# A change to a kernel

A Trainium2 kernel in Tile for eight cores. Each change is traced through the code before it is run; then its result is given, and at the end why.

## The inputs

From the reference program:

~~~python
kernel_name = 'mk_perceiver_d1_seqx_r4_82156e'
~~~

The reference program's inputs, by name, type and shape, before any split over the cores:

~~~text
x: bfloat16 [64, 32, 256]
ctx_1024: bfloat16 [64, 257, 256]
L0_xattn_Wk: bfloat16 [256, 256]
L0_xattn_Wv: bfloat16 [256, 256]
L0_xattn_bv: bfloat16 [256]
L0_xattn_Wq: bfloat16 [256, 256]
L0_xattn_bq: bfloat16 [256]
L0_xattn_Wo: bfloat16 [256, 256]
L0_xattn_bo: bfloat16 [256]
L0_attn_w_qkv: bfloat16 [256, 3072]
L0_attn_w_gate: bfloat16 [256, 1024]
L0_attn_w_out: bfloat16 [1024, 256]
L0_ffn_gate_w: bfloat16 [8, 256]
L0_ffn_w1: bfloat16 [8, 1024, 256]
L0_ffn_w2: bfloat16 [8, 256, 1024]
L0_ffn_w3: bfloat16 [8, 1024, 256]
~~~

## The kernel

This version passes the check below.

~~~python
import numpy as np
import ml_dtypes
from concourse import bass, mybir
from concourse.libnrt import PhysicalAddress
from concourse.replica_groups import get_dma_mask_from_physical, logical_to_physical_core_id
BF = mybir.dt.bfloat16
F32 = mybir.dt.float32
U32 = mybir.dt.uint32
I32 = mybir.dt.int32
ACT = mybir.ActivationFunctionType
OP = mybir.AluOpType
AX = mybir.AxisListType
GROUPS = [list(range(8))]
ALL = ("core_a", "core_b", "hbm")
EPS = 1e-5
CAP = 128
def input_shard_spec():
    return {
        "x": (ALL, None, None),
        "ctx_1024": (ALL, None, None),
    }
def _constants():
    p = np.arange(128)
    eye = (p[:, None] == p[None, :])
    batch_of = (p[:, None] // 32 == np.arange(4)[None, :])
    causal = (p[:, None] // 32 == p[None, :] // 32) & (p[:, None] <= p[None, :])
    before = p[:, None] < p[None, :]
    slots = np.broadcast_to(np.arange(1, 2 * CAP + 1)[None, :], (128, 2 * CAP))
    experts = np.broadcast_to(np.arange(8)[None, :], (128, 8))
    early = np.concatenate([eye, batch_of], axis=1)
    late = np.concatenate([causal, before, np.ones((128, 128)), slots, experts], axis=1)
    return early.astype(ml_dtypes.bfloat16), late.astype(ml_dtypes.bfloat16)
def kernel(tc, ins, outs):
    nc = tc.nc
    pe, dve, act, pool = nc.tensor, nc.vector, nc.scalar, nc.gpsimd
    out = outs[0]
    early_np, late_np = _constants()
    early_d = nc.inline_tensor(early_np, name="early_consts")
    late_d = nc.inline_tensor(late_np, name="late_consts")
    with tc.sbuf_pool(name="sb", bufs=1) as sb, \
            tc.sbuf_pool(name="wk", bufs=2) as wk, \
            tc.psum_pool(name="ps", bufs=7) as ps, \
            tc.psum_pool(name="pf", bufs=1) as pf, \
            tc.manual_schedule(engines={mybir.EngineType.PE, mybir.EngineType.Activation, mybir.EngineType.DVE}):
        def bank(name):
            return ps.tile([128, 512], F32, name=name, tag="mm")
        def tbank(name):
            return bank(name)[:].bitcast(BF)
        early = sb.tile([128, 132], BF, name="early")
        late = sb.tile([128, 3 * 128 + 2 * CAP + 8], BF, name="late")
        xin = sb.tile([128, 2, 256], BF, name="xin")
        wq = sb.tile([128, 2, 256], BF, name="wq")
        wk_ = sb.tile([128, 2, 256], BF, name="wkx")
        wv = sb.tile([128, 2, 256], BF, name="wv")
        wo = sb.tile([128, 2, 256], BF, name="wo")
        rows = sb.tile([1, 3, 256], BF, name="rows")
        ctx = [sb.tile([128, 4, 2, 256], BF, name=f"ctx{t}") for t in range(2)]
        cl = [sb.tile([4, 256], BF, name=f"cl{t}") for t in range(2)]
        gw = sb.tile([8, 256], BF, name="gw")
        wqkv = [sb.tile([128, 2, 1024], BF, name=f"wqkv{c}") for c in range(3)]
        wgate = sb.tile([128, 2, 1024], BF, name="wgate")
        wout = sb.tile([128, 8, 256], BF, name="wout")
        w1 = sb.tile([128, 8, 256], BF, name="w1")
        w3 = sb.tile([128, 8, 256], BF, name="w3")
        w2 = sb.tile([128, 2, 1024], BF, name="w2")
        def two(ap):
            return ap.rearrange("(a p) d -> p a d", p=128)
        ld = nc.sync.dma_start
        def load_ctx(b, q):
            q(out=ctx[b // 4][:, b % 4], in_=ins["ctx_1024"][b, 0:256, :].rearrange("(k p) d -> p k d", p=128))
        warm = sb.tile([128, 512], BF, name="warm")
        dve.memset(warm[:], 0.0)
        sc = act.dma_start
        ld(out=xin[:], in_=two(ins["x"][:].rearrange("b t d -> (b t) d")))
        sc(out=early[:], in_=early_d[:])
        load_ctx(0, ld)
        load_ctx(1, sc)
        ld(out=wq[:], in_=two(ins["L0_xattn_Wq"][:]))
        sc(out=wk_[:], in_=two(ins["L0_xattn_Wk"][:]))
        load_ctx(2, ld)
        load_ctx(3, sc)
        start_exp = sb.tile([128, 1], BF, name="start_exp")
        act.activation(start_exp[:], warm[:, 0:1], ACT.Exp)
        for j, nm in enumerate(("bq", "bv", "bo")):
            ld(out=rows[:, j, :], in_=ins["L0_xattn_" + nm][:].unsqueeze(0))
        for t in range(2):
            pool.dma_start(out=cl[t][:], in_=ins["ctx_1024"][4 * t:4 * t + 4, 256, :])
        ld(out=wo[:], in_=two(ins["L0_xattn_Wo"][:]))
        ld(out=wv[:], in_=two(ins["L0_xattn_Wv"][:]))
        ld(out=gw[:], in_=ins["L0_ffn_gate_w"][:])
        for b in range(4, 8):
            load_ctx(b, ld)
        for c in range(2):
            ld(out=wqkv[c][:], in_=two(ins["L0_attn_w_qkv"][:, 1024 * c:1024 * c + 1024]))
        ld(out=wqkv[2][:], in_=two(ins["L0_attn_w_qkv"][:, 2048:3072]))
        ld(out=wgate[:], in_=two(ins["L0_attn_w_gate"][:]))
        ld(out=late[:], in_=late_d[:])
        ld(out=wout[:], in_=two(ins["L0_attn_w_out"][:]))
        def load_expert(e, dsts):
            for dst, nm in zip(dsts, ("L0_ffn_w1", "L0_ffn_w3", "L0_ffn_w2")):
                ld(out=dst, in_=ins[nm][bass.ds(e, 1)].rearrange("o (a p) d -> p (o a) d", p=128))
        load_expert(nc.sync.partition_id(), (w1[:], w3[:], w2[:]))
        ident = early[:, 0:128]
        batch_of = early[:, 128:132]
        causal = late[:, 0:128]
        before = late[:, 128:256]
        ones = late[:, 256:384]
        slots = late[:, 384:384 + 2 * CAP]
        experts = late[:, 384 + 2 * CAP:]
        causal4 = causal.unsqueeze(1).to_broadcast([128, 4, 128])
        one_row = sb.tile([1, 128], BF, name="one_row")
        dve.memset(one_row[:], 1.0)
        neg_half = sb.tile([128, 1], F32, name="neg_half")
        dve.memset(neg_half[:], -0.5)
        vv = sb.tile([128, 2, 16, 65], BF, name="vv")
        dve.memset(vv[:, :, :, 64:65], 1.0)
        everys = [sb.tile([128, 8, 2, 128], BF, name=f"every{dh}") for dh in range(2)]
        identf = sb.tile([128, 128], F32, name="identf")
        filler = pf.tile([128, 512], F32, name="filler")
        def keep_warm(n):
            for i in range(n):
                pe.matmul(filler[:, 0:256], warm[:, 0:128], warm[:, 0:256], start=True, stop=True)
        def stats(src, tag):
            mv = sb.tile([128, 2], F32, name=f"mv_{tag}")
            rs = sb.tile([128, 1], F32, name=f"rs_{tag}")
            st = sb.tile([128, 6], F32, name=f"st_{tag}")
            dve.bn_stats(st[:], src)
            dve.bn_aggr(mv[:], st[:])
            dve.tensor_scalar(rs[:], mv[:, 1:2], EPS, None, op0=OP.add)
            pool.tensor_tensor(rs[:], rs[:], neg_half[:], op=OP.pow)
            return mv, rs
        def normalize(dst, src, mv, rs):
            dve.tensor_scalar(dst, src, mv[:, 0:1], rs[:], op0=OP.subtract, op1=OP.mult)
        def transpose_tok(src, dst, tag, copy):
            tb = tbank(f"tb_{tag}")
            for h in range(2):
                pe.transpose(tb[:, h * 128:h * 128 + 128], src[:, h * 128:h * 128 + 128], ident)
            copy(dst, tb[:, 0:256].rearrange("p (h t) -> p h t", h=2))
        amat = sb.tile([128, 2, 256], BF, name="amat")
        mmat = sb.tile([128, 2, 256], BF, name="mmat")
        woT = sb.tile([128, 2, 256], BF, name="woT")
        qb = sb.tile([128, 2], F32, name="qb")
        crow = sb.tile([1, 256], BF, name="crow")
        cb = sb.tile([128, 256], BF, name="cb")
        cols = sb.tile([128, 4], BF, name="cols")
        xc = sb.tile([128, 2, 256], F32, name="xc")
        x1 = sb.tile([128, 2, 256], F32, name="x1")
        x2 = sb.tile([128, 2, 256], F32, name="x2")
        ctxT = [sb.tile([128, 2, 4, 257], BF, name=f"ctxT{t}") for t in range(2)]
        xnT = [sb.tile([128, 2, 128], BF, name=f"xnT{t}") for t in range(2)]
        qT = [sb.tile([128, 2, 128], BF, name=f"qT{t}") for t in range(2)]
        pr = [sb.tile([128, 257], BF, name=f"pr{t}") for t in range(2)]
        pl = [sb.tile([128, 4], BF, name=f"pl{t}") for t in range(2)]
        sm = [sb.tile([128, 1], F32, name=f"sm{t}") for t in range(2)]
        rc = [sb.tile([128, 1], F32, name=f"rc{t}") for t in range(2)]
        pT = [sb.tile([128, 2, 128], BF, name=f"pT{t}") for t in range(2)]
        plT = [sb.tile([4, 128], BF, name=f"plT{t}") for t in range(2)]
        oT = [sb.tile([128, 2, 128], BF, name=f"oT{t}") for t in range(2)]
        def fold_qk():
            amat_ps = bank("amat_ps")
            for dh in range(2):
                for eh in range(2):
                    pe.matmul(amat_ps[:, dh * 256:dh * 256 + 256], wq[:, eh, dh * 128:dh * 128 + 128], wk_[:, eh, :], start=(eh == 0), stop=(eh == 1))
            act.copy(amat[:], amat_ps[:].rearrange("p (a d) -> p a d", a=2))
        def bias_cols(j):
            col_ps = bank(f"col_ps{j}")
            for eh in range(2):
                pe.matmul(col_ps[:, eh:eh + 1], rows[0:1, j, eh * 128:eh * 128 + 128], one_row[0:1, 0:1], start=True, stop=True)
            act.copy(cols[:, 2 * j:2 * j + 2], col_ps[:, 0:2])
        def fold_bq():
            qb_ps = bank("qb_ps")
            for dh in range(2):
                for eh in range(2):
                    pe.matmul(qb_ps[:, dh:dh + 1], wk_[:, eh, dh * 128:dh * 128 + 128], cols[:, eh:eh + 1], start=(eh == 0), stop=(eh == 1))
            act.copy(qb[:], qb_ps[:, 0:2])
        def transpose_wo():
            tb = tbank("woT")
            for eh in range(2):
                for fh in range(2):
                    pe.transpose(tb[:, eh * 256 + fh * 128:eh * 256 + fh * 128 + 128], wo[:, fh, eh * 128:eh * 128 + 128], ident)
            dve.tensor_copy(woT[:], tb[:, 0:512].rearrange("p (a d) -> p a d", a=2))
        def fold_vo():
            mmat_ps = bank("mmat_ps")
            for dh in range(2):
                for eh in range(2):
                    pe.matmul(mmat_ps[:, dh * 256:dh * 256 + 256], wv[:, eh, dh * 128:dh * 128 + 128], woT[:, eh, :], start=(eh == 0), stop=(eh == 1))
            act.copy(mmat[:], mmat_ps[:].rearrange("p (a d) -> p a d", a=2))
        def fold_bias():
            crow_ps = bank("crow_ps")
            for eh in range(2):
                pe.matmul(crow_ps[0:1, 0:256], cols[:, 2 + eh:3 + eh], woT[:, eh, :], start=(eh == 0), stop=False)
            pe.matmul(crow_ps[0:1, 0:256], one_row[0:1, 0:1], rows[0:1, 2, :], start=False, stop=True)
            act.copy(crow[:], crow_ps[0:1, 0:256])
        def bias_rows():
            cb_ps = bank("cb_ps")
            pe.matmul(cb_ps[:, 0:256], one_row[0:1, :], crow[:], start=True, stop=True)
            act.copy(cb[:], cb_ps[:, 0:256])
            for t in range(2):
                pool.tensor_tensor(xc[:, t], xin[:, t], cb[:], op=OP.add)
        def queries(t):
            q_ps = bank(f"q_ps{t}")
            for oh in range(2):
                for dh in range(2):
                    pe.matmul(q_ps[:, oh * 128:oh * 128 + 128], amat[:, dh, oh * 128:oh * 128 + 128], xnT[t][:, dh, :], start=(dh == 0), stop=(dh == 1))
            for oh in range(2):
                dve.tensor_scalar(qT[t][:, oh, :], q_ps[:, oh * 128:oh * 128 + 128], qb[:, oh:oh + 1], 1.0 / 16.0, op0=OP.add, op1=OP.mult)
        def last_keys():
            tb = tbank("clT")
            for t in range(2):
                for dh in range(2):
                    pe.transpose(tb[:, (t * 2 + dh) * 4:(t * 2 + dh) * 4 + 4], cl[t][:, dh * 128:dh * 128 + 128], ident[0:4, 0:4])
            for t in range(2):
                act.copy(ctxT[t][:, :, :, 256], tb[:, t * 8:t * 8 + 8].rearrange("p (h b) -> p h b", h=2))
        def context(t, b, eng):
            tb = tbank(f"ctxT{t}{b}")
            tv = tb[:, 0:512].rearrange("p (h k) -> p h k", h=2)
            for kt in range(2):
                for dh in range(2):
                    pe.transpose(tv[:, dh, kt * 128:kt * 128 + 128], ctx[t][:, b, kt, dh * 128:dh * 128 + 128], ident)
            eng(ctxT[t][:, :, b, 0:256], tv)
        def softmax(t):
            sp = bank(f"s_ps{t}")
            for b in range(4):
                for dh in range(2):
                    pe.matmul(sp[32 * b:32 * b + 32, 0:257], qT[t][:, dh, 32 * b:32 * b + 32], ctxT[t][:, dh, b, :], start=(dh == 0), stop=(dh == 1), tile_position=(0, 32 * b))
            nm = wk.tile([128, 1], F32, name=f"nm{t}", tag=f"nm{t}")
            dve.tensor_reduce(nm[:], sp[:, 0:257], axis=AX.X, op=OP.max, negate=True)
            act.activation(pr[t][:], sp[:, 0:257], ACT.Exp, bias=nm[:], scale=1.0, accum_out=sm[t][:])
        def last_probs(t):
            dve.tensor_tensor(pl[t][:], batch_of, pr[t][:, 256:257].to_broadcast([128, 4]), op=OP.mult)
            dve.reciprocal(rc[t][:], sm[t][:])
        def probs(t):
            tb = tbank(f"pT{t}")
            for kt in range(2):
                pe.transpose(tb[:, kt * 128:kt * 128 + 128], pr[t][:, kt * 128:kt * 128 + 128], ident)
            pe.transpose(tb[0:4, 256:384], pl[t][:], ident)
            dve.tensor_copy(pT[t][:], tb[:, 0:256].rearrange("p (k t) -> p k t", k=2))
            act.copy(plT[t][:], tb[0:4, 256:384])
        def gather(t):
            o_ps = bank(f"o_ps{t}")
            for dh in range(2):
                pe.matmul(o_ps[:, dh * 128:dh * 128 + 128], cl[t][:, dh * 128:dh * 128 + 128], plT[t][:], start=True, stop=False, skip_group_check=True)
                for b in range(4):
                    for kt in range(2):
                        pe.matmul(o_ps[:, dh * 128 + 32 * b:dh * 128 + 32 * b + 32], ctx[t][:, b, kt, dh * 128:dh * 128 + 128], pT[t][:, kt, 32 * b:32 * b + 32], start=False, stop=(kt == 1), skip_group_check=True)
            act.copy(oT[t][:], o_ps[:, 0:256].rearrange("p (h t) -> p h t", h=2))
        def project(t):
            a_ps = bank(f"a_ps{t}")
            for dh in range(2):
                pe.matmul(a_ps[:, 0:256], oT[t][:, dh, :], mmat[:, dh, :], start=(dh == 0), stop=(dh == 1))
            dve.scalar_tensor_tensor(x1[:, t], a_ps[:, 0:256], rc[t][:], xc[:, t], op0=OP.mult, op1=OP.add)
        gg = sb.tile([128, 2, 16, 64], BF, name="gg")
        xbT = [sb.tile([128, 2, 128], BF, name=f"xbT{t}") for t in range(2)]
        qk = [sb.tile([128, 8, 2, 128], BF, name=f"qk{t}") for t in range(2)]
        og = [sb.tile([128, 16, 64], BF, name=f"og{t}") for t in range(2)]
        ogT = [sb.tile([128, 8, 128], BF, name=f"ogT{t}") for t in range(2)]
        ams = {}
        exs = {}
        atss = {}
        def features(t, j2):
            f_ps = bank(f"f_ps{t}{j2}")
            for ji in range(2):
                j = 2 * j2 + ji
                for s in range(2):
                    for dh in range(2):
                        pe.matmul(f_ps[:, (2 * ji + s) * 128:(2 * ji + s) * 128 + 128], wqkv[s][:, dh, j * 128:j * 128 + 128], xbT[t][:, dh, :], start=(dh == 0), stop=(dh == 1))
            ex = wk.tile([128, 512], BF, name=f"ex{t}{j2}", tag="ex", bufs=4)
            act.activation(ex[:], f_ps[:], ACT.Exp)
            exs[t, j2] = ex, f_ps
        def clamp(t, j2, eng):
            ex, f_ps = exs[t, j2]
            eng.tensor_scalar(ex[:], ex[:], 1.0, None, op0=OP.min)
        def elu(t, j2):
            ex, f_ps = exs[t, j2]
            dve.scalar_tensor_tensor(qk[t][:, 2 * j2:2 * j2 + 2].rearrange("p j s t -> p (j s t)"), f_ps[:], 1.0, ex[:], op0=OP.add, op1=OP.max)
        def values(t, c):
            v_ps = bank(f"v_ps{t}{c}")
            for dh in range(2):
                pe.matmul(v_ps[:], xbT[t][:, dh, :], wqkv[2][:, dh, 512 * c:512 * c + 512], start=(dh == 0), stop=(dh == 1))
            act.copy(vv[:, t, 8 * c:8 * c + 8, 0:64], v_ps[:].rearrange("p (h d) -> p h d", h=8))
        def gates(t, c):
            g_ps = bank(f"g_ps{t}{c}")
            for dh in range(2):
                pe.matmul(g_ps[:], xbT[t][:, dh, :], wgate[:, dh, 512 * c:512 * c + 512], start=(dh == 0), stop=(dh == 1))
            act.activation(gg[:, t, 8 * c:8 * c + 8, :], g_ps[:].rearrange("p (h d) -> p h d", h=8), ACT.Tanh, scale=0.5)
        def scores(t, g):
            ats = [bank(f"at_ps{t}{g}{q}") for q in range(2)]
            for q in range(2):
                for i in range(4):
                    j = 4 * g + i
                    pe.matmul(ats[q][:, i * 128:i * 128 + 128], qk[t][64 * q:64 * q + 64, j, 1, :], qk[t][64 * q:64 * q + 64, j, 0, :], start=True, stop=True)
            atss[t, g] = ats
        def mask_scores(t, g):
            for q in range(2):
                am = wk.tile([128, 4, 128], BF, name=f"am{t}{g}{q}", tag=f"am{q}", bufs=2)
                dve.tensor_tensor(am[:], atss[t, g][q][:].rearrange("p (h t) -> p h t", h=4), causal4, op=OP.mult)
                ams[t, g, q] = am
        def mix(t, g):
            ogv = og[t][:].rearrange("p (g i q) d -> p g q i d", g=2, q=2)
            ggv = gg[:, t].rearrange("p (g i q) d -> p g q i d", g=2, q=2)
            nvs = []
            for q in range(2):
                n_ps = bank(f"n_ps{t}{g}{q}")
                nv = n_ps[:, 0:260].rearrange("p (h d) -> p h d", h=4)
                for i in range(4):
                    pe.matmul(nv[:, i, :], ams[t, g, q][:, i, :], vv[:, t, 8 * g + 2 * i + q, :], start=True, stop=True)
                nvs.append(nv)
            for q in range(2):
                nv = nvs[q]
                dn = wk.tile([128, 4], F32, name=f"dn{t}{g}{q}", tag="dn")
                dve.tensor_scalar(dn[:], nv[:, :, 64], 2.0, 2e-6, op0=OP.mult, op1=OP.add)
                og1 = wk.tile([128, 4, 64], BF, name=f"og1{t}{g}{q}", tag="og1")
                dve.scalar_tensor_tensor(og1[:], ggv[:, g, q], 1.0, nv[:, :, 0:64], op0=OP.add, op1=OP.mult)
                rd = wk.tile([128, 4], F32, name=f"rd{t}{g}{q}", tag="rd")
                dve.reciprocal(rd[:], dn[:])
                eng = dve if (t, g, q) == (1, 1, 1) else pool
                eng.tensor_tensor(ogv[:, g, q], og1[:], rd[:].unsqueeze(2).to_broadcast([128, 4, 64]), op=OP.mult)
        def flip(t, half):
            ogf = og[t][:].rearrange("p h d -> p (h d)")
            tb = tbank(f"ogT{t}{half}")
            for kt in range(4):
                pe.transpose(tb[:, kt * 128:kt * 128 + 128], ogf[:, (4 * half + kt) * 128:(4 * half + kt) * 128 + 128], ident)
            act.copy(ogT[t][:, 4 * half:4 * half + 4], tb[:, 0:512].rearrange("p (k t) -> p k t", k=4))
        y_ps = {}
        def output(t, half):
            if half == 0:
                y_ps[t] = bank(f"y_ps{t}")
            for kt in range(4 * half, 4 * half + 4):
                pe.matmul(y_ps[t][:, 0:256], ogT[t][:, kt, :], wout[:, kt, :], start=(kt == 0), stop=(kt == 7))
        def residual(t):
            dve.tensor_tensor(x2[:, t], x1[:, t], y_ps[t][:, 0:256], op=OP.add)
        gcT = sb.tile([128, 2, 8], F32, name="gcT")
        gcen = sb.tile([8, 256], F32, name="gcen")
        def centre_router():
            gsum = sb.tile([8, 1], F32, name="gsum")
            dve.tensor_reduce(gsum[:], gw[:], axis=AX.X, op=OP.add)
            dve.tensor_scalar(gsum[:], gsum[:], 1.0 / 256.0, None, op0=OP.mult)
            dve.tensor_scalar(gcen[:], gw[:], gsum[:], None, op0=OP.subtract)
        woutT = sb.tile([128, 2, 8, 128], BF, name="woutT")
        gch = sb.tile([128, 2, 16], BF, name="gch")
        wog = sb.tile([128, 2, 8, 8], BF, name="wog")
        wogf = sb.tile([128, 8, 8], F32, name="wogf")
        x1T = [sb.tile([128, 2, 128], F32, name=f"x1T{t}") for t in range(2)]
        def router_weights():
            g_ps = bank("gcT_ps")
            for dh in range(2):
                pe.transpose(g_ps[:, dh * 8:dh * 8 + 8], gcen[:, dh * 128:dh * 128 + 128], identf[0:8, 0:8])
            act.copy(gcT[:], g_ps[:, 0:16].rearrange("p (h e) -> p h e", h=2))
            dve.tensor_copy(gch[:, :, 0:8], gcT[:])
            dve.tensor_tensor(gch[:, :, 8:16], gcT[:], gch[:, :, 0:8], op=OP.subtract)
        def flip_wout(dh, eng):
            tb = tbank("woutT")
            for kt in range(8):
                pe.transpose(tb[:, kt * 128:kt * 128 + 128], wout[:, kt, dh * 128:dh * 128 + 128], ident)
            eng(woutT[:, dh], tb[:].rearrange("p (a b) -> p a b", a=8))
        def fold_router():
            r_ps = bank("wog_ps")
            rv = r_ps[:, 0:128].rearrange("p (k e) -> p k e", k=8)
            for kt in range(8):
                for dh in range(2):
                    pe.matmul(rv[:, kt, :], woutT[:, dh, kt, :], gch[:, dh, :], start=(dh == 0), stop=(dh == 1))
            act.copy(wogf[:], rv[:, :, 8:16])
            dve.tensor_tensor(wogf[:], wogf[:], rv[:, :, 0:8], op=OP.add)
            dve.tensor_copy(wog[:, 0], wogf[:])
            dve.tensor_tensor(wog[:, 1], wogf[:], wog[:, 0], op=OP.subtract)
        def flip_x1(t):
            xt_ps = bank(f"xt_ps{t}")
            for h in range(2):
                pe.transpose(xt_ps[:, h * 128:h * 128 + 128], x1[:, t, h * 128:h * 128 + 128], identf[:])
            act.copy(x1T[t][:], xt_ps[:, 0:256].rearrange("p (k t) -> p k t", k=2))
        m8 = sb.tile([128, 2, 8], F32, name="m8")
        i8 = sb.tile([128, 2, 8], U32, name="i8")
        oh = sb.tile([128, 2, 2, 8], F32, name="oh")
        mask = sb.tile([128, 2, 8], BF, name="mask")
        posm = sb.tile([128, 2, 8], F32, name="posm")
        xh = sb.tile([128, 2, 256], BF, name="xh")
        pick = sb.tile([128, 2, 8, CAP], BF, name="pick")
        cstats = {}
        sc_ps = {}
        def router_scores(t, half):
            if half == 0:
                sc_ps[t] = bank(f"sc_ps{t}")
                for h in range(2):
                    pe.matmul(sc_ps[t][:, 0:8], x1T[t][:, h, :], gcT[:, h, :], start=(h == 0), stop=False)
            for kt in range(4 * half, 4 * half + 4):
                for part in range(2):
                    pe.matmul(sc_ps[t][:, 0:8], ogT[t][:, kt, :], wog[:, part, kt, :], start=False, stop=(kt == 7 and part == 1))
        def router_top(t):
            dve.max(m8[:, t], sc_ps[t][:, 0:8])
            dve.max_index(i8[:, t], m8[:, t], sc_ps[t][:, 0:8])
            dve.tensor_tensor(oh[:, t], experts.unsqueeze(1).to_broadcast([128, 2, 8]), i8[:, t, 0:2].unsqueeze(2).to_broadcast([128, 2, 8]), op=OP.is_equal)
            dve.tensor_tensor(mask[:, t], oh[:, t, 0], oh[:, t, 1], op=OP.add)
        def router_slots(t):
            pos_ps = bank(f"pos_ps{t}")
            if t == 1:
                pe.matmul(pos_ps[:, 0:8], ones, mask[:, 0], start=True, stop=False)
            pe.matmul(pos_ps[:, 0:8], before, mask[:, t], start=(t == 0), stop=True)
            dve.scalar_tensor_tensor(posm[:, t], pos_ps[:, 0:8], 1.0, mask[:, t], op0=OP.add, op1=OP.mult)
        def router_rows(t):
            normalize(xh[:, t], x2[:, t], *cstats[t])
        def picks(t, h):
            dve.tensor_tensor(pick[:, t, :, 64 * h:64 * h + 64], slots[:, 64 * h:64 * h + 64].unsqueeze(1).to_broadcast([128, 8, 64]), posm[:, t].unsqueeze(2).to_broadcast([128, 8, 64]), op=OP.is_equal)
        w1T = sb.tile([128, 2, 8, 128], BF, name="w1T")
        w3T = sb.tile([128, 2, 8, 128], BF, name="w3T")
        w2T = sb.tile([128, 8, 256], BF, name="w2T")
        def flip_up(src, dst, dh):
            tb = tbank("wT")
            for ht in range(8):
                pe.transpose(tb[:, ht * 128:ht * 128 + 128], src[:, ht, dh * 128:dh * 128 + 128], ident)
            act.copy(dst[:, dh], tb[:].rearrange("p (a b) -> p a b", a=8))
        def flip_down(src, dst, dh):
            tb = tbank("w2T")
            for ht in range(8):
                pe.transpose(tb[:, ht * 128:ht * 128 + 128], src[:, dh, ht * 128:ht * 128 + 128], ident)
            act.copy(dst[:, :, dh * 128:dh * 128 + 128], tb[:].rearrange("p (a b) -> p a b", a=8))
        def up_weights(k, dh):
            flip_up(*((w1, w1T), (w3, w3T))[k], dh)
        def down_weights(dh):
            flip_down(w2, w2T, dh)
        keep_warm(17)
        ln = {}
        for t in range(2):
            ln[t] = stats(xin[:, t], f"a{t}")
        xn = [sb.tile([128, 256], BF, name=f"xn{t}") for t in range(2)]
        def ln_in(t):
            transpose_tok(xn[t], xnT[t][:], f"xn{t}", dve.tensor_copy)
        for t in range(2):
            normalize(xn[t][:], xin[:, t], *ln[t])
        xb = [sb.tile([128, 256], BF, name=f"xb{t}") for t in range(2)]
        def ln_mid(t):
            transpose_tok(xb[t], xbT[t][:], f"xb{t}", dve.tensor_copy)
        dc, ac = dve.tensor_copy, act.copy
        ln_in(0)
        context(0, 0, ac)
        context(0, 1, dc)
        fold_qk()
        ln_in(1)
        bias_cols(0)
        context(0, 2, dc)
        context(0, 3, ac)
        bias_cols(1)
        fold_bq()
        last_keys()
        queries(0)
        transpose_wo()
        queries(1)
        softmax(0)
        fold_bias()
        context(1, 0, dc)
        context(1, 1, ac)
        last_probs(0)
        bias_rows()
        context(1, 2, dc)
        probs(0)
        context(1, 3, dc)
        fold_vo()
        softmax(1)
        gather(0)
        dve.tensor_copy(identf[:], ident)
        last_probs(1)
        probs(1)
        project(0)
        ln[0] = stats(x1[:, 0], "b0")
        gather(1)
        keep_warm(8)
        centre_router()
        normalize(xb[0][:], x1[:, 0], *ln[0])
        router_weights()
        ln_mid(0)
        project(1)
        ln[1] = stats(x1[:, 1], "b1")
        features(0, 0)
        clamp(0, 0, dve)
        elu(0, 0)
        features(0, 1)
        values(0, 0)
        normalize(xb[1][:], x1[:, 1], *ln[1])
        clamp(0, 1, dve)
        elu(0, 1)
        ln_mid(1)
        features(0, 2)
        clamp(0, 2, pool)
        scores(0, 0)
        mask_scores(0, 0)
        features(0, 3)
        clamp(0, 3, dve)
        gates(0, 0)
        elu(0, 3)
        features(1, 0)
        elu(0, 2)
        clamp(1, 0, dve)
        mix(0, 0)
        elu(1, 0)
        features(1, 1)
        clamp(1, 1, pool)
        scores(0, 1)
        mask_scores(0, 1)
        flip_x1(0)
        values(0, 1)
        values(1, 0)
        gates(0, 1)
        features(1, 2)
        clamp(1, 2, dve)
        elu(1, 1)
        flip_wout(0, ac)
        mix(0, 1)
        scores(1, 0)
        elu(1, 2)
        mask_scores(1, 0)
        features(1, 3)
        clamp(1, 3, pool)
        flip(0, 0)
        gates(1, 0)
        flip_wout(1, ac)
        mix(1, 0)
        elu(1, 3)
        values(1, 1)
        flip(0, 1)
        scores(1, 1)
        fold_router()
        mask_scores(1, 1)
        gates(1, 1)
        output(0, 0)
        up_weights(0, 0)
        mix(1, 1)
        flip_x1(1)
        flip(1, 0)
        output(0, 1)
        router_scores(0, 0)
        router_scores(0, 1)
        router_top(0)
        residual(0)
        output(1, 0)
        flip(1, 1)
        router_scores(1, 0)
        router_slots(0)
        cstats[0] = stats(x2[:, 0], "c0")
        up_weights(0, 1)
        picks(0, 0)
        router_scores(1, 1)
        output(1, 1)
        router_top(1)
        residual(1)
        up_weights(1, 0)
        router_slots(1)
        cstats[1] = stats(x2[:, 1], "c1")
        router_rows(0)
        picks(1, 0)
        router_rows(1)
        up_weights(1, 1)
        recvs = []
        wt = sb.tile([128, 2, 4], F32, name="wt")
        comb = sb.tile([128, 2, 8], F32, name="comb")
        silu_ready = sb.tile([128, 1], F32, name="silu_ready")
        def dispatch(h):
            send = sb.tile([128, 8, 2, 64], BF, name=f"send{h}")
            recv = sb.tile([128, 8, 2, 64], BF, name=f"recv{h}")
            for dh in range(2):
                d_ps = bank(f"d_ps{h}{dh}")
                for t in range(2):
                    pe.matmul(d_ps[:], xh[:, t, dh * 128:dh * 128 + 128], pick[:, t, :, 64 * h:64 * h + 64], start=(t == 0), stop=(t == 1))
                eng = act.copy if dh == 0 else dve.tensor_copy
                eng(send[:, :, dh, :], d_ps[:].rearrange("p (e c) -> p e c", e=8))
            sendf = send[:].rearrange("p e h c -> p e (h c)")
            recvf = recv[:].rearrange("p e h c -> p e (h c)")
            with tc.collective(replica_groups=GROUPS, shared_outs=[recvf], sems=1, stream=f"disp{h}") as cc:
                inc = cc.remote_dma_broadcast_einops(recvf, sendf, remote_sem=cc.sems[0], rearrange="R p S f -> S p R f")
                cc.wait_inc(cc.sems[0], inc, acquire=[recvf])
            recvs.append(recv)
        dispatch(0)
        full_ps = bank("full_ps")
        for t in range(2):
            pe.matmul(full_ps[:, 0:8], ones, mask[:, t], start=(t == 0), stop=(t == 1))
        down_weights(0)
        dve.tensor_tensor(wt[:, :, 0], m8[:, :, 1], m8[:, :, 0], op=OP.subtract)
        for t in range(2):
            dve.tensor_tensor(wt[:, t, 0:1], wt[:, t, 0:1], cstats[t][1][:], op=OP.mult)
        act.activation(wt[:, :, 1], wt[:, :, 0], ACT.Exp)
        act.activation(silu_ready[:], wt[:, 0, 1:2], ACT.Silu)
        down_weights(1)
        fullest = sb.tile([128, 1], F32, name="fullest")
        dve.tensor_reduce(fullest[:], full_ps[:, 0:8], axis=AX.X, op=OP.max)
        fullest_i = sb.tile([128, 1], I32, name="fullest_i")
        dve.tensor_copy(fullest_i[:], fullest[:])
        picks(0, 1)
        picks(1, 1)
        dve.tensor_scalar(wt[:, :, 0], wt[:, :, 1], 1.0, None, op0=OP.add)
        dve.reciprocal(wt[:, :, 2], wt[:, :, 0])
        dve.tensor_tensor(wt[:, :, 3], wt[:, :, 2], wt[:, :, 1], op=OP.mult)
        dve.tensor_tensor(oh[:], oh[:], wt[:, :, 2:4].unsqueeze(3).to_broadcast([128, 2, 2, 8]), op=OP.mult)
        dve.tensor_tensor(comb[:], oh[:, :, 0], oh[:, :, 1], op=OP.add)
        used = nc.values_load(fullest_i[0:1, 0:1], engines=mybir.ALL_ENGINES, min_val=0, max_val=256)
        late_comb = sb.tile([128, 2, 8], F32, name="late_comb")
        xhT = sb.tile([128, 2, 2, 128], BF, name="xhT")
        late_sl = sb.tile([128, 256], BF, name="late_sl")
        raw1, raw3 = [w[:].rearrange("p a (b d) -> p (a b) d", b=4) for w in wqkv[0:2]]
        raw2 = wqkv[2][:]
        flat1 = wgate[:].rearrange("p a (b d) -> p a b d", b=8)
        flat3, flat2 = [c[:].rearrange("p b k d -> p (b k d)") for c in ctx]
        flat3 = flat3.rearrange("p (a b d) -> p a b d", a=2, b=8)
        flat2 = flat2.rearrange("p (a d) -> p a d", a=8)
        lateT = qk[0][:].rearrange("p j s t -> p j (s t)")
        with tc.If(used > CAP):
            dve.scalar_tensor_tensor(late_comb[:], posm[:], float(CAP) + 0.5, comb[:], op0=OP.is_gt, op1=OP.mult)
            for t in range(2):
                transpose_tok(xh[:, t], xhT[:, :, t, :], f"late{t}", dve.tensor_copy)
            with tc.For_i(0, 8) as e:
                load_expert(e, (raw1, raw3, raw2))
                for dh in range(2):
                    flip_up(raw1, flat1, dh)
                    flip_up(raw3, flat3, dh)
                    flip_down(raw2, flat2, dh)
                for ht in range(8):
                    h1 = bank(f"late_h1{ht}")
                    h3 = bank(f"late_h3{ht}")
                    for wT, hp in ((flat1, h1), (flat3, h3)):
                        for dh in range(2):
                            pe.matmul(hp[:, 0:256], wT[:, dh, ht, :], xhT[:, dh].rearrange("p t c -> p (t c)"), start=(dh == 0), stop=(dh == 1))
                    act.activation(late_sl[:], h1[:, 0:256], ACT.Silu)
                    dve.tensor_tensor(lateT[:, ht], late_sl[:], h3[:, 0:256], op=OP.mult)
                for t in range(2):
                    yp = bank(f"late_y{t}")
                    for ht in range(8):
                        pe.matmul(yp[:, 0:256], lateT[:, ht, t * 128:t * 128 + 128], flat2[:, ht, :], start=(ht == 0), stop=(ht == 7))
                    dve.scalar_tensor_tensor(x2[:, t], yp[:, 0:256], late_comb[:, t, bass.ds(e, 1)], x2[:, t], op0=OP.mult, op1=OP.add)
        pwT = sb.tile([CAP, 8, 2, 128], BF, name="pwT")
        pw = sb.tile([128, 2, 8, CAP], BF, name="pw")
        def weigh(t, g):
            dve.tensor_tensor(pw[:, t, 4 * g:4 * g + 4], pick[:, t, 4 * g:4 * g + 4], comb[:, t, 4 * g:4 * g + 4].unsqueeze(2).to_broadcast([128, 4, CAP]), op=OP.mult)
        def scatter_weights(t):
            tb = tbank(f"pwT{t}")
            for e in range(8):
                pe.transpose(tb[:, e * 128:e * 128 + 128], pw[:, t, e], ident)
            act.copy(pwT[:, :, t, :], tb[:].rearrange("p (e t) -> p e t", e=8))
        hT = sb.tile([128, 8, 8, CAP], BF, name="hT")
        for half in range(2):
            for ht in range(8):
                h1 = bank(f"h1{half}{ht}")
                h3 = bank(f"h3{half}{ht}")
                for wT, hp in ((w1T, h1), (w3T, h3)):
                    for dh in range(2):
                        pe.matmul(hp[:], wT[:, dh, ht, :], recvs[half][:, :, dh, :], start=(dh == 0), stop=(dh == 1))
                sl = wk.tile([128, 512], BF, name=f"sl{half}{ht}", tag="sl", bufs=3)
                act.activation(sl[:], h1[:], ACT.Silu)
                dve.tensor_tensor(hT[:, ht, :, 64 * half:64 * half + 64], sl[:].rearrange("p (r c) -> p r c", r=8), h3[:].rearrange("p (r c) -> p r c", r=8), op=OP.mult)
                if half == 0 and ht == 0:
                    dispatch(1)
                if half == 0 and ht in (2, 3, 4, 5):
                    weigh((ht - 2) // 2, ht % 2)
        scatter_weights(0)
        scatter_weights(1)
        yrecvs = []
        res = [sb.tile([128, 2, 128], BF, name=f"res{dh}") for dh in range(2)]
        def return_rows(dh, groups, between=None):
            ysend = sb.tile([CAP, 8, 128], BF, name=f"ysend{dh}")
            yrecv = sb.tile([CAP, 8, 128], BF, name=f"yrecv{dh}")
            yrecvs.append(yrecv)
            for i, (r0, r1) in enumerate(groups):
                yp = bank(f"yp{dh}{r0}")
                for r in range(r0, r1):
                    for ht in range(8):
                        pe.matmul(yp[:, (r - r0) * 128:(r - r0) * 128 + 128], hT[:, ht, r, :], w2T[:, ht, dh * 128:dh * 128 + 128], start=(ht == 0), stop=(ht == 7))
                eng = dve.tensor_copy if i == len(groups) - 1 else act.copy
                eng(ysend[:, r0:r1], yp[:, 0:(r1 - r0) * 128].rearrange("p (r d) -> p r d", d=128))
                if between and i == 0:
                    between()
            with tc.collective(replica_groups=GROUPS, shared_outs=[yrecv[:]], sems=1, stream=f"back{dh}") as cc:
                inc = cc.remote_dma_broadcast_einops(yrecv[:], ysend[:], remote_sem=cc.sems[0], rearrange="R p S f -> S p R f")
                cc.wait_inc(cc.sems[0], inc, acquire=[yrecv[:]])
        sums = {}
        def gather_rows(dh):
            for t in range(2):
                r_ps = bank(f"r_ps{t}{dh}")
                for e in range(8):
                    pe.matmul(r_ps[:, 0:128], pwT[:, e, t, :], yrecvs[dh][:, e, :], start=(e == 0), stop=(e == 7))
                sums[t, dh] = r_ps
        def add_rows(dh):
            for t in range(2):
                dve.tensor_tensor(res[dh][:, t, :], x2[:, t, dh * 128:dh * 128 + 128], sums[t, dh][:, 0:128], op=OP.add)
        ov = out[:].rearrange("b q d -> (b q) d").rearrange("(r t p) d -> p r t d", r=8, t=2)
        def publish(dh):
            with tc.collective(replica_groups=GROUPS, shared_outs=[everys[dh][:]], sems=1, stream=f"rows{dh}") as cc:
                for arm in tc.SwitchCoreId([mybir.EngineType.Pool, mybir.EngineType.SP], n=512):
                    rank = arm.logical % 8
                    root = arm.logical - rank
                    arrivals = 0
                    for r in range(1, 8):
                        src = logical_to_physical_core_id(root + r, arm.node_id_4)
                        dst = logical_to_physical_core_id(root, arm.node_id_4)
                        engines = get_dma_mask_from_physical(src, dst)
                        arrivals += bin(engines).count("1")
                        if r == rank:
                            pa = PhysicalAddress.from_phys(dst)
                            cc.remote_dma(everys[dh][:, rank], res[dh][:], remote_sem=cc.sems[0], pid=pa.pnc, routing_id=pa.rid, dma_engine_mask=engines)
                    if rank == 0:
                        nc.sync.dma_start(out=ov[:, 0, :, dh * 128:dh * 128 + 128], in_=res[dh][:])
                        cc.wait_entry_barrier(synchronizes=[everys[dh][:]])
                        cc.wait_inc(cc.sems[0], arrivals, acquire=[everys[dh][:]])
                        for t in range(2):
                            nc.sync.dma_start(out=ov[:, 1:8, t, dh * 128:dh * 128 + 128], in_=everys[dh][:, 1:8, t, :])
        return_rows(0, ((0, 4), (4, 8)))
        return_rows(1, ((0, 4), (4, 6), (6, 8)), lambda: gather_rows(0))
        add_rows(0)
        publish(0)
        keep_warm(8)
        gather_rows(1)
        add_rows(1)
        publish(1)
~~~

## The check

Each version is built for the chip and then run in the instruction-level simulator with its race detector on. The run must end, and the outputs must be finite and agree with the reference within bounds. A version can fail by a data race, a semaphore race, a deadlock, NaN or inf, wrong values, a read of memory that it has not written, or a refusal by the build. The simulator fills memory that was never written with NaN and refuses most reads of bytes that still belong to an earlier tile. Tile gives a tile its slot at its first write; tiles of one tag take their slots in the order in which the code first writes them, while other ready work may be reordered; a deadlock over slots is found when the kernel is built. The race detector takes semaphore waits and drains, with what follows from them, as order. Queue order serves between TensorE's matmuls and transposes, except in the row-tile case below; on another engine it does not order a compute instruction's write after an earlier compute instruction's read, whatever the distance. It also counts as data races, when nothing orders them, two engines on one PSUM bank and 32-partition quadrant, reads included; two matmuls from different row tiles of one tiling mode into one bank and quadrant; and two Pool instructions in which different Q7 cores both read or both write the same 16 partitions, the cores being counted from each operand's start partition. A wait on an engine's compute instruction covers its earlier compute instructions. Most reads of SBUF or PSUM bytes last written under another tensor's name are refused, padding included.

## Change 1, to the kernel above

~~~diff
--- before.py
+++ after.py
@@ -390,11 +390,16 @@
             dve.max_index(i8[:, t], m8[:, t], sc_ps[t][:, 0:8])
             dve.tensor_tensor(oh[:, t], experts.unsqueeze(1).to_broadcast([128, 2, 8]), i8[:, t, 0:2].unsqueeze(2).to_broadcast([128, 2, 8]), op=OP.is_equal)
             dve.tensor_tensor(mask[:, t], oh[:, t, 0], oh[:, t, 1], op=OP.add)
+        full_ps = []
         def router_slots(t):
             pos_ps = bank(f"pos_ps{t}")
             if t == 1:
                 pe.matmul(pos_ps[:, 0:8], ones, mask[:, 0], start=True, stop=False)
             pe.matmul(pos_ps[:, 0:8], before, mask[:, t], start=(t == 0), stop=True)
+            if t == 1:
+                full_ps.append(bank("full_ps"))
+                for u in range(2):
+                    pe.matmul(full_ps[0][:, 0:8], ones, mask[:, u], start=(u == 0), stop=(u == 1))
             dve.scalar_tensor_tensor(posm[:, t], pos_ps[:, 0:8], 1.0, mask[:, t], op0=OP.add, op1=OP.mult)
         def router_rows(t):
             normalize(xh[:, t], x2[:, t], *cstats[t])
@@ -462,72 +467,73 @@
         project(0)
         ln[0] = stats(x1[:, 0], "b0")
         gather(1)
-        keep_warm(8)
-        centre_router()
+        keep_warm(5)
         normalize(xb[0][:], x1[:, 0], *ln[0])
-        router_weights()
         ln_mid(0)
         project(1)
         ln[1] = stats(x1[:, 1], "b1")
         features(0, 0)
         clamp(0, 0, dve)
+        features(0, 1)
         elu(0, 0)
-        features(0, 1)
-        values(0, 0)
         normalize(xb[1][:], x1[:, 1], *ln[1])
         clamp(0, 1, dve)
+        values(0, 0)
+        ln_mid(1)
         elu(0, 1)
-        ln_mid(1)
+        features(1, 0)
+        scores(0, 0)
+        mask_scores(0, 0)
+        features(1, 1)
+        clamp(1, 0, dve)
+        elu(1, 0)
+        gates(0, 0)
+        clamp(1, 1, dve)
+        elu(1, 1)
         features(0, 2)
         clamp(0, 2, pool)
-        scores(0, 0)
-        mask_scores(0, 0)
+        mix(0, 0)
+        values(1, 0)
+        scores(1, 0)
+        centre_router()
+        mask_scores(1, 0)
         features(0, 3)
-        clamp(0, 3, dve)
-        gates(0, 0)
+        clamp(0, 3, pool)
+        gates(1, 0)
+        elu(0, 2)
+        flip_x1(0)
+        features(1, 2)
+        clamp(1, 2, pool)
+        router_weights()
+        mix(1, 0)
         elu(0, 3)
-        features(1, 0)
-        elu(0, 2)
-        clamp(1, 0, dve)
-        mix(0, 0)
-        elu(1, 0)
-        features(1, 1)
-        clamp(1, 1, pool)
+        flip_wout(0, ac)
+        values(0, 1)
         scores(0, 1)
+        flip(0, 0)
         mask_scores(0, 1)
-        flip_x1(0)
-        values(0, 1)
-        values(1, 0)
-        gates(0, 1)
-        features(1, 2)
-        clamp(1, 2, dve)
-        elu(1, 1)
-        flip_wout(0, ac)
-        mix(0, 1)
-        scores(1, 0)
-        elu(1, 2)
-        mask_scores(1, 0)
         features(1, 3)
         clamp(1, 3, pool)
-        flip(0, 0)
-        gates(1, 0)
+        gates(0, 1)
         flip_wout(1, ac)
-        mix(1, 0)
+        elu(1, 2)
+        flip_x1(1)
+        mix(0, 1)
+        up_weights(0, 0)
+        values(1, 1)
         elu(1, 3)
-        values(1, 1)
+        fold_router()
+        scores(1, 1)
+        flip(1, 0)
+        gates(1, 1)
+        mask_scores(1, 1)
         flip(0, 1)
-        scores(1, 1)
-        fold_router()
-        mask_scores(1, 1)
-        gates(1, 1)
         output(0, 0)
-        up_weights(0, 0)
+        router_scores(0, 0)
+        output(0, 1)
+        router_scores(0, 1)
         mix(1, 1)
-        flip_x1(1)
-        flip(1, 0)
-        output(0, 1)
-        router_scores(0, 0)
-        router_scores(0, 1)
+        up_weights(0, 1)
         router_top(0)
         residual(0)
         output(1, 0)
@@ -535,60 +541,57 @@
         router_scores(1, 0)
         router_slots(0)
         cstats[0] = stats(x2[:, 0], "c0")
-        up_weights(0, 1)
         picks(0, 0)
         router_scores(1, 1)
         output(1, 1)
+        up_weights(1, 0)
         router_top(1)
         residual(1)
-        up_weights(1, 0)
         router_slots(1)
         cstats[1] = stats(x2[:, 1], "c1")
         router_rows(0)
+        up_weights(1, 1)
         picks(1, 0)
-        router_rows(1)
-        up_weights(1, 1)
         recvs = []
+        d_banks = {}
         wt = sb.tile([128, 2, 4], F32, name="wt")
+        ohw = sb.tile([128, 2, 2, 8], F32, name="ohw")
         comb = sb.tile([128, 2, 8], F32, name="comb")
         silu_ready = sb.tile([128, 1], F32, name="silu_ready")
+        fullest = sb.tile([128, 1], F32, name="fullest")
+        fullest_i = sb.tile([128, 1], I32, name="fullest_i")
+        def pack(h):
+            for dh in range(2):
+                d_banks[h, dh] = bank(f"d_ps{h}{dh}")
+                for t in range(2):
+                    pe.matmul(d_banks[h, dh][:], xh[:, t, dh * 128:dh * 128 + 128], pick[:, t, :, 64 * h:64 * h + 64], start=(t == 0), stop=(t == 1))
         def dispatch(h):
             send = sb.tile([128, 8, 2, 64], BF, name=f"send{h}")
             recv = sb.tile([128, 8, 2, 64], BF, name=f"recv{h}")
             for dh in range(2):
-                d_ps = bank(f"d_ps{h}{dh}")
-                for t in range(2):
-                    pe.matmul(d_ps[:], xh[:, t, dh * 128:dh * 128 + 128], pick[:, t, :, 64 * h:64 * h + 64], start=(t == 0), stop=(t == 1))
                 eng = act.copy if dh == 0 else dve.tensor_copy
-                eng(send[:, :, dh, :], d_ps[:].rearrange("p (e c) -> p e c", e=8))
+                eng(send[:, :, dh, :], d_banks[h, dh][:].rearrange("p (e c) -> p e c", e=8))
             sendf = send[:].rearrange("p e h c -> p e (h c)")
             recvf = recv[:].rearrange("p e h c -> p e (h c)")
             with tc.collective(replica_groups=GROUPS, shared_outs=[recvf], sems=1, stream=f"disp{h}") as cc:
                 inc = cc.remote_dma_broadcast_einops(recvf, sendf, remote_sem=cc.sems[0], rearrange="R p S f -> S p R f")
                 cc.wait_inc(cc.sems[0], inc, acquire=[recvf])
             recvs.append(recv)
-        dispatch(0)
-        full_ps = bank("full_ps")
-        for t in range(2):
-            pe.matmul(full_ps[:, 0:8], ones, mask[:, t], start=(t == 0), stop=(t == 1))
-        down_weights(0)
-        dve.tensor_tensor(wt[:, :, 0], m8[:, :, 1], m8[:, :, 0], op=OP.subtract)
-        for t in range(2):
-            dve.tensor_tensor(wt[:, t, 0:1], wt[:, t, 0:1], cstats[t][1][:], op=OP.mult)
-        act.activation(wt[:, :, 1], wt[:, :, 0], ACT.Exp)
-        act.activation(silu_ready[:], wt[:, 0, 1:2], ACT.Silu)
-        down_weights(1)
-        fullest = sb.tile([128, 1], F32, name="fullest")
-        dve.tensor_reduce(fullest[:], full_ps[:, 0:8], axis=AX.X, op=OP.max)
-        fullest_i = sb.tile([128, 1], I32, name="fullest_i")
+        def gate_weights():
+            dve.tensor_tensor(wt[:, :, 0], m8[:, :, 1], m8[:, :, 0], op=OP.subtract)
+            for t in range(2):
+                dve.tensor_tensor(wt[:, t, 0:1], wt[:, t, 0:1], cstats[t][1][:], op=OP.mult)
+            act.activation(wt[:, :, 1], wt[:, :, 0], ACT.Exp)
+        def combine_weights():
+            dve.tensor_scalar(wt[:, :, 0], wt[:, :, 1], 1.0, None, op0=OP.add)
+            dve.reciprocal(wt[:, :, 2], wt[:, :, 0])
+            dve.tensor_tensor(wt[:, :, 3], wt[:, :, 2], wt[:, :, 1], op=OP.mult)
+            dve.tensor_tensor(ohw[:], oh[:], wt[:, :, 2:4].unsqueeze(3).to_broadcast([128, 2, 2, 8]), op=OP.mult)
+            dve.tensor_tensor(comb[:], ohw[:, :, 0], ohw[:, :, 1], op=OP.add)
+        dve.tensor_reduce(fullest[:], full_ps[0][:, 0:8], axis=AX.X, op=OP.max)
         dve.tensor_copy(fullest_i[:], fullest[:])
-        picks(0, 1)
-        picks(1, 1)
-        dve.tensor_scalar(wt[:, :, 0], wt[:, :, 1], 1.0, None, op0=OP.add)
-        dve.reciprocal(wt[:, :, 2], wt[:, :, 0])
-        dve.tensor_tensor(wt[:, :, 3], wt[:, :, 2], wt[:, :, 1], op=OP.mult)
-        dve.tensor_tensor(oh[:], oh[:], wt[:, :, 2:4].unsqueeze(3).to_broadcast([128, 2, 2, 8]), op=OP.mult)
-        dve.tensor_tensor(comb[:], oh[:, :, 0], oh[:, :, 1], op=OP.add)
+        router_rows(1)
+        pack(0)
         used = nc.values_load(fullest_i[0:1, 0:1], engines=mybir.ALL_ENGINES, min_val=0, max_val=256)
         late_comb = sb.tile([128, 2, 8], F32, name="late_comb")
         xhT = sb.tile([128, 2, 2, 128], BF, name="xhT")
@@ -601,6 +604,8 @@
         flat2 = flat2.rearrange("p (a d) -> p a d", a=8)
         lateT = qk[0][:].rearrange("p j s t -> p j (s t)")
         with tc.If(used > CAP):
+            gate_weights()
+            combine_weights()
             dve.scalar_tensor_tensor(late_comb[:], posm[:], float(CAP) + 0.5, comb[:], op0=OP.is_gt, op1=OP.mult)
             for t in range(2):
                 transpose_tok(xh[:, t], xhT[:, :, t, :], f"late{t}", dve.tensor_copy)
@@ -623,6 +628,13 @@
                     for ht in range(8):
                         pe.matmul(yp[:, 0:256], lateT[:, ht, t * 128:t * 128 + 128], flat2[:, ht, :], start=(ht == 0), stop=(ht == 7))
                     dve.scalar_tensor_tensor(x2[:, t], yp[:, 0:256], late_comb[:, t, bass.ds(e, 1)], x2[:, t], op0=OP.mult, op1=OP.add)
+        dispatch(0)
+        gate_weights()
+        act.activation(silu_ready[:], wt[:, 0, 1:2], ACT.Silu)
+        down_weights(0)
+        picks(0, 1)
+        picks(1, 1)
+        combine_weights()
         pwT = sb.tile([CAP, 8, 2, 128], BF, name="pwT")
         pw = sb.tile([128, 2, 8, CAP], BF, name="pw")
         def weigh(t, g):
@@ -644,7 +656,10 @@
                 act.activation(sl[:], h1[:], ACT.Silu)
                 dve.tensor_tensor(hT[:, ht, :, 64 * half:64 * half + 64], sl[:].rearrange("p (r c) -> p r c", r=8), h3[:].rearrange("p (r c) -> p r c", r=8), op=OP.mult)
                 if half == 0 and ht == 0:
+                    pack(1)
                     dispatch(1)
+                if half == 0 and ht == 1:
+                    down_weights(1)
                 if half == 0 and ht in (2, 3, 4, 5):
                     weigh((ht - 2) // 2, ht % 2)
         scatter_weights(0)
@@ -699,9 +714,11 @@
                         for t in range(2):
                             nc.sync.dma_start(out=ov[:, 1:8, t, dh * 128:dh * 128 + 128], in_=everys[dh][:, 1:8, t, :])
         return_rows(0, ((0, 4), (4, 8)))
-        return_rows(1, ((0, 4), (4, 6), (6, 8)), lambda: gather_rows(0))
-        add_rows(0)
-        publish(0)
+        def first_half():
+            gather_rows(0)
+            add_rows(0)
+            publish(0)
+        return_rows(1, ((0, 4), (4, 6), (6, 8)), first_half)
         keep_warm(8)
         gather_rows(1)
         add_rows(1)
~~~

### Trace

1. Diff inventory.
- `router_slots(1)` gains bank `full_ps` and two matmuls, kept in a list.
- The middle section is reordered. `keep_warm(8)` becomes 5; `centre_router` and `router_weights` move later; features, values, gates, scores, mix, flips and weight transposes are interleaved differently. Tags touched: "mm" (7 banks), "ex" (4), "am0"/"am1" (2), and "dn", "og1" and "rd" of mix (2 each).
- `router_rows(1)` moves after the `fullest` reduce. New `ohw` is [128,2,2,8] F32. `pack(h)` takes the dispatch matmuls into `d_banks`.
- `gate_weights` and `combine_weights` become functions, called inside the If and again after it.
- `dispatch(0)`, `down_weights(0)` and `picks(.,1)` move after the If; `pack(1)` and `down_weights(1)` go into the ht loop.
- `add_rows(0)` and `publish(0)` run inside `return_rows(1)`, after its first group.

2. Is "mm" a strict rotation or a free pool? In the passing code, `features(1,1)` takes a bank, and then come two score banks, xt, v, v, g and `f_ps12`, the seventh after it. `elu(1,1)`, which frees `f_ps11`, stands behind `clamp(1,2)` on the Vector queue, and that clamp needs `f_ps12`. A rotation would lock there, so any free slot serves. The measure is therefore the number of banks whose last reader is still ahead in code order.

3. Bank count, first part. f00 and f01 are live together (2); `elu(0,0)` frees one, values makes 2, the `ln_mid(1)` bank 2, and `elu(0,1)` leaves 0. f10 plus two score banks is 3. f10 and f11 are 2, both freed by their elus. f02 plus two n_ps is 3; f02 plus scores(1,0) is 3; f02, f03 and g is 3; f03, f12 and g_ps is 3; with mix(1,0) it is 4. f12 plus scores(0,1) plus the flip bank is 4. f12, f13 and transients is 3; f13 with mix(0,1) is 3. All are below 7.

4. Bank count, second part. scores(1,1) with the flip bank and g is at most 4. y0 and sc0 with two n_ps is 4, and with `up_weights(0,1)` at most 5. y1 and sc1 with the flip, pos and up-weight banks stays at or below 4. pos1 and full is 2. Every count fits, and each release stands before the allocation that could need it.

5. Does any consumer now stand ahead of its producer? `scores(0,0)` reads j 0..3 of `qk[0]`, filled by elu(0,0) and elu(0,1), both earlier. scores(1,0) follows elu(1,0) and elu(1,1). scores(0,1) reads j 4..7 and follows elu(0,2) and elu(0,3). scores(1,1) follows elu(1,2) and elu(1,3).

6. mix(0,0) needs values(0,0), gates(0,0) and its mask: all earlier. mix(1,0) follows values(1,0) and gates(1,0); mix(0,1) follows values(0,1) and gates(0,1); mix(1,1) follows values(1,1) and gates(1,1). flip(0,0) follows mix(0,0), flip(1,0) follows mix(1,0), flip(0,1) follows mix(0,1), and flip(1,1) follows mix(1,1). `vv`'s column 64 is still set by the early memset.

7. Router chain: `centre_router` writes `gcen` before `router_weights` transposes it with `identf`, which is copied after `gather(0)`. `fold_router` comes after both `flip_wout` calls and after `gch`. `router_scores(0,0)` reads `x1T[0]`, `gcT`, `wog` and `ogT[0]` half 0, all written. `router_scores(1,0)` has `flip_x1(1)` and `flip(1,0)` before it. Its half 1 follows flip(1,1).

8. Wk tags. ex order is 00, 01, 10, 11, 02, 03, 12, 13, with at most two live against 4 slots. am: (0,0) is read by mix before (1,0) is masked, and so on; one pair is live. Pool clamps work in place as before. Their elus stand later in the code, and Tile generates the waits from the accesses to `ex`.

9. Row tiles: `scores` keeps q=0 and q=1 in separate banks, `ats[q]`. A reused bank is rewritten only after its reader releases it. f_ps is read by ScalarE and later by VectorE in one bank. The elu also needs `ex`, which the clamp writes after the Exp, so the two reads are ordered by data.

10. `full_ps`: matmuls read `mask[:, 0]` and `mask[:, 1]`, both written by then; start on u=0, stop on u=1, in a bank of its own, so no other group's bits are cleared. The reduce reads columns 0:8.

11. `pack(0)` reads `xh` (both router_rows done) and pick columns 0..63 (picks(0,0), picks(1,0) done). Its two banks stay live across the If. Inside the If the largest demand is h1 and h3 of consecutive ht; with only five slots left, h1/h3 of ht=0 are released by Silu and tensor_tensor before ht=1 needs them. 2+2 fits. No body line touches `d_banks`, and either path leaves them for `dispatch(0)`.

12. Does running the weights twice corrupt anything? The old code multiplied `oh` in place; a second pass would have squared the weights. The new line writes `ohw[:]` from `oh[:]`, and `wt[:, :, 0]` starts again from `m8`. Both passes give the same `comb`. `late_comb` has its `comb` inside the branch, and `weigh` has the one after it. The rewrites of `wt` and `comb` follow earlier reads on the same engine or on the other one, which queue order alone does not order, but these are tracked tile accesses for which Tile generates the semaphores.

13. If body overwrites: wqkv, ctx, wgate and `qk[0]` have all been consumed. `w2` is not among them, so `down_weights` after the If still reads the core's own expert. x2 is changed after `cstats` and `xh` were formed, as needed.

14. `pack(1)` at ht=0 reads pick columns 64..127, written by picks(.,1) before the loop. h1 and h3 of ht=0 are already read. `down_weights(1)` at ht=1 fills the second half of `w2T`, first read in `return_rows(1)`. `weigh` starts at ht=2, after `combine_weights`.

15. `publish(0)` before back1: can cores wait in a ring? Rank 0 waits for rows0 `arrivals`; rank r's rows0 send needs `res[0]`, hence `yrecvs[0]`, hence every core's back0, already issued. Nothing there needs rank 0's back1. All cores run one program order, so the earliest unfinished collective can always proceed. `between()` is called before `with tc.collective(... back{dh})`, so there is no nesting. `yrecvs[0]` stays the first entry. The inner workings of the collective helper are left out.

16. `gather_rows(0)` holds two banks until `add_rows(0)`; yp of group 0 is copied before `between`. The count is 2, then 1 per group. `add_rows(0)` reads x2 and sums, and `res[0]` is written before the send.

17. Space: `ohw` adds 128 bytes per partition. A rough sum of the tiles is near 190 KiB against about 208, so it fits.

18. Weighing: no fault is met. The riskiest access is `d_banks[0, dh]` held across the If and read afterwards. It is closed by the live count of step 11 and by the body touching only its own banks. Second is rows0 ahead of back1, closed by `res[0]` depending on back0 alone. The forecast is that the version passes, with residual doubt about PSUM tiles carried across a conditional.

Verdict before the run: it passes the check (chance of passing: 82 in 100).

### Result

The version deadlocked.

~~~text
concourse.bass_interp.DeadlockException: Deadlock detected!
Tile tb_late0_1052 (needed by I-1041, BassTileConditionalBlock from kernel.py::606) is waiting for a slot of tag 'mm' of pool 'ps' (bufs=7); only 2 of that tag's slots are held (by d_ps00_1018, d_ps01_1021), but this control-flow block can't start until as many are free as its body uses.
If the tiles on a line above must be live at the same time, raise bufs= for their tag or give some of them another tag.
Core 0, ins I-1221, InstTensorCopy from kernel.py::573 deadlocked waiting for instruction I-1041, BassTileConditionalBlock from kernel.py::606 to start in instruction I-1221
Core 0, ins I-1222, InstTensorCopy from kernel.py::573 deadlocked waiting for instruction I-1041, BassTileConditionalBlock from kernel.py::606 to start in instruction I-1222
Core 0, ins I-1226, InstRemoteDMABroadcastHostgenTriggerAnt from kernel.py::577 deadlocked waiting for instruction I-1222, InstTensorCopy from kernel.py::573 to complete in instruction I-1226
Core 0, ins I-1226, InstRemoteDMABroadcastHostgenTriggerAnt from kernel.py::577 deadlocked waiting for instruction I-1221, InstTensorCopy from kernel.py::573 to complete in instruction I-1226
Core 0, ins I-1227, InstRemoteWaitInc from kernel.py::578 deadlocked waiting for instruction I-1226, InstRemoteDMABroadcastHostgenTriggerAnt from kernel.py::577 to complete in instruction I-1227
Core 0, ins I-1228, InstTensorTensor from kernel.py::581 deadlocked waiting for instruction I-1046, InstTensorScalarPtr from kernel.py::586 to complete in instruction I-1228
Core 0, ins I-1228, InstTensorTensor from kernel.py::581 deadlocked waiting for instruction I-1043, InstTensorTensor from kernel.py::583 to complete in instruction I-1228
Core 0, ins I-1228, InstTensorTensor from kernel.py::581 deadlocked waiting for instruction I-1047, InstReciprocal from kernel.py::587 to complete in instruction I-1228
[cut]
~~~

## Trying a fix

The message says that the block of `with tc.If(used > CAP)` cannot start until as many `mm` slots are free as its body uses. Of seven, `d_ps00` and `d_ps01` hold two, so five are free and the body uses more. The change put `pack(0)` before the If but `dispatch(0)`, whose copies I-1221 and I-1222 are the banks' only readers, after it. The copies wait for the block I-1041 to start, and the block waits for their banks. Step 11 counted five slots as enough by letting banks recycle inside the body, but the demand is taken at its start. A repair must empty both banks before the If. Copying them to `send` inside `pack` does so and keeps the packing ahead of the branch; `pack(1)` has no branch before its copies.

~~~diff
--- before.py
+++ after.py
@@ -554,5 +554,5 @@
         picks(1, 0)
         recvs = []
-        d_banks = {}
+        sends = {}
         wt = sb.tile([128, 2, 4], F32, name="wt")
         ohw = sb.tile([128, 2, 2, 8], F32, name="ohw")
@@ -562,14 +562,15 @@
         fullest_i = sb.tile([128, 1], I32, name="fullest_i")
         def pack(h):
-            for dh in range(2):
-                d_banks[h, dh] = bank(f"d_ps{h}{dh}")
+            send = sb.tile([128, 8, 2, 64], BF, name=f"send{h}")
+            sends[h] = send
+            for dh in range(2):
+                d_ps = bank(f"d_ps{h}{dh}")
                 for t in range(2):
-                    pe.matmul(d_banks[h, dh][:], xh[:, t, dh * 128:dh * 128 + 128], pick[:, t, :, 64 * h:64 * h + 64], start=(t == 0), stop=(t == 1))
+                    pe.matmul(d_ps[:], xh[:, t, dh * 128:dh * 128 + 128], pick[:, t, :, 64 * h:64 * h + 64], start=(t == 0), stop=(t == 1))
+                eng = act.copy if dh == 0 else dve.tensor_copy
+                eng(send[:, :, dh, :], d_ps[:].rearrange("p (e c) -> p e c", e=8))
         def dispatch(h):
-            send = sb.tile([128, 8, 2, 64], BF, name=f"send{h}")
+            send = sends[h]
             recv = sb.tile([128, 8, 2, 64], BF, name=f"recv{h}")
-            for dh in range(2):
-                eng = act.copy if dh == 0 else dve.tensor_copy
-                eng(send[:, :, dh, :], d_banks[h, dh][:].rearrange("p (e c) -> p e c", e=8))
             sendf = send[:].rearrange("p e h c -> p e (h c)")
             recvf = recv[:].rearrange("p e h c -> p e (h c)")
~~~

Both `d_ps` banks are now read before the If, so no `mm` slot is held across it and all seven can be free, as in the passing kernel. `send0` stays live across the branch in SBUF; its size is unchanged and the body does not touch it. The SBUF total does not grow. The remaining doubt lies in what the deadlock may have hidden: the weights computed twice and `publish(0)` ahead of the second return. Chance of passing: 88 in 100.

The patched version passed the check.

The run confirms that emptying both banks before the If closes the deadlock, and that nothing behind it fails the check; the patched version was not run on a chip. The patch cures the fault for the check. `pack(0)` and the collective keep their places; only the two copies to `send0` give up their place behind the branch. The try's sentence that a repair must empty both banks before the If is too strict: moving `pack(0)` behind the If, just before `dispatch(0)`, would also leave no `mm` slot held across it, though that version was not run.

## Why change 1 failed

The rule comes from the message: where the tiles that hold a tag's slots are ones that the body does not use, a control-flow block starts only when as many slots of the tag are free as its body uses, at most all of them. The body names 26 `mm` tiles, so its demand is likely all seven slots; the message prints no figure. In the passing kernel the copies of `dispatch(0)` and the reduce of `full_ps` stood before the If, so every `mm` slot could be freed first.

On a chip. The build stops while the instructions are being ordered, so no program exists and nothing reaches a chip.

The trace in hindsight. Step 11 failed. It saw that the two banks "stay live across the If" and then counted "with only five slots left, h1/h3 of ht=0 are released by Silu and tensor_tensor before ht=1 needs them. 2+2 fits." This assumed that a conditional body takes slots one at a time, as straight-line code does. The printed order `pack(0)`, `with tc.If(used > CAP):`, `dispatch(0)`, set beside a body with more than seven `bank`/`tbank` tiles on a seven-slot tag, was the place to stop.

Step 18 named the right access as riskiest but closed it with that count. Step 2's measure, banks whose last reader is still ahead in code order, serves for straight-line code, but it does not hold for a conditional block. Step 18's other worry, `publish(0)` ahead of the second return, was no fault: the patched version keeps that order and passed.

To carry over. When a change makes a pool tile that the body does not use live across a Tile If, add the slots it holds to what the body uses of the same tag, as counted at the block's start, not to the body's momentary live count.
